# A change to a kernel

A Trainium2 kernel in raw Bass. Each change is traced through the code before it is run; then its result is given, and at the end why.

## The inputs

The reference program's inputs, by name, type and shape:

~~~text
x: float32 [8, 256, 128]
ctx_768: float32 [8, 256, 96]
L0_xattn_Wq: float32 [128, 128]
L0_xattn_Wk: float32 [128, 96]
L0_xattn_Wv: float32 [128, 96]
L0_xattn_Wo: float32 [128, 128]
L0_ffn_gate_w: float32 [128, 8]
L0_ffn_gate_b: float32 [8]
L0_ffn_sw1: float32 [1, 128, 256]
L0_ffn_sb1: float32 [1, 256]
L0_ffn_sw2: float32 [1, 128, 128]
L0_ffn_sb2: float32 [1, 128]
L0_ffn_rw1: float32 [8, 128, 256]
L0_ffn_rb1: float32 [8, 256]
L0_ffn_rw2: float32 [8, 128, 128]
L0_ffn_rb2: float32 [8, 128]
~~~

## The kernel

This version passes the check below.

~~~python
from contextlib import ExitStack
import concourse.bass as bass
from concourse import mybir
F32 = mybir.dt.float32
F32R = mybir.dt.float32r
ALU = mybir.AluOpType
ACT = mybir.ActivationFunctionType
X = mybir.AxisListType.X
P = 128
EPS = 1e-5
def xattn_moe_kernel(nc, x, ctx, wq, wk, wv, wo, gate_w, gate_b, sw1, sb1, sw2, sb2, rw1, rb1, rw2, rb2, out):
    B, S, D = x.shape
    DC = ctx.shape[2]
    E = rw1.shape[0]
    NX = E + 1
    FF = rw2.shape[1]
    IB = S // P
    CB = 2
    TC = CB * IB
    N = TC * P
    C = B // CB
    assert D == P and FF == P and N == 512 and NX % 3 == 0
    with ExitStack() as stack:
        def sb(name, shape, dt=F32):
            return stack.enter_context(nc.sbuf_tensor(name, shape, dt))
        def sem(name):
            return stack.enter_context(nc.semaphore(name))
        bank = [stack.enter_context(nc.psum_tensor(f"bank{i}", [P, 512], F32)) for i in range(8)]
        x_sb = sb("x_sb", [P, B * IB, D])
        ctx_sb = sb("ctx_sb", [P, B * IB, DC])
        wq_sb, wk_sb, wv_sb, wo_sb = sb("wq_sb", [P, D]), sb("wk_sb", [P, DC]), sb("wv_sb", [P, DC]), sb("wo_sb", [P, D])
        w1_sb = sb("w1_sb", [P, NX, 2 * FF])
        w2_sb = sb("w2_sb", [P, NX, D])
        b1_rows = sb("b1_rows", [NX, 2 * FF])
        b2_rows = sb("b2_rows", [P, D])
        sb2_col = sb("sb2_col", [P, 1])
        gate_w_sb = sb("gate_w_sb", [P, E])
        gate_b_sb = sb("gate_b_sb", [P, E])
        ident = sb("ident", [P, P])
        mean_of_partitions = sb("mean_of_partitions", [P, P])
        minus_half = sb("minus_half", [P, 8])
        descending = sb("descending", [P, E])
        pick_f = sb("pick_f", [P, E, P])
        pick = sb("pick", [P, E, P], F32R)
        wo_t = sb("wo_t", [P, D])
        qk_w = sb("qk_w", [P, DC])
        vo_w = sb("vo_w", [DC, D])
        b1_cols = sb("b1_cols", [P, 2, NX])
        w1_head, w1_rest = sb("w1_head", [P, NX, 2 * FF], F32R), sb("w1_rest", [P, NX, 2 * FF], F32R)
        b2_head, b2_rest = sb("b2_head", [P, D], F32R), sb("b2_rest", [P, D], F32R)
        gate_parts = sb("gate_parts", [P, 2, E], F32R)
        ln_stats = sb("ln_stats", [P, 2, TC, 6])
        ln_mv = sb("ln_mv", [P, 2, TC, 2])
        ln_veps = sb("ln_veps", [P, 2, TC])
        ln_rstd = sb("ln_rstd", [P, 2, TC])
        xn = sb("xn", [P, 2, TC, D])
        xn_t = sb("xn_t", [P, N])
        ctx_t = sb("ctx_t", [DC, N])
        t_sb = sb("t_sb", [DC, N])
        v_sb = sb("v_sb", [P, C, TC, D])
        sim_sq = sb("sim_sq", [P, CB])
        row_max = sb("row_max", [P, CB, IB])
        sim_stats = sb("sim_stats", [P, CB, 6])
        sim_mv = sb("sim_mv", [P, CB, 2])
        sim_avg = sb("sim_avg", [P, CB, 2])
        sim_veps = sb("sim_veps", [P, CB])
        sim_r = sb("sim_r", [P, CB])
        neg_max = sb("neg_max", [P, CB, IB])
        prob = sb("prob", [P, CB, IB, S])
        row_sum = sb("row_sum", [P, CB, IB])
        row_inv = sb("row_inv", [P, CB, IB])
        prob_t = sb("prob_t", [P, CB, IB, S])
        x1 = sb("x1", [P, B * IB, D])
        logits_part = sb("logits_part", [P, TC, E])
        logits = sb("logits", [P, TC, E])
        g_sum, g_inv = sb("g_sum", [P, TC]), sb("g_inv", [P, TC])
        g_z, g_exp, g_p = sb("g_z", [P, TC, E]), sb("g_exp", [P, TC, E]), sb("g_p", [P, TC, E])
        g_best = [sb(f"g_best{k}", [P, TC]) for k in range(2)]
        g_first = [sb(f"g_first{k}", [P, TC]) for k in range(2)]
        g_eq = [sb(f"g_eq{k}", [P, TC, E]) for k in range(2)]
        g_rank = [sb(f"g_rank{k}", [P, TC, E]) for k in range(2)]
        g_hot = [sb(f"g_hot{k}", [P, TC, E]) for k in range(2)]
        g_left, g_mask, g_cw = sb("g_left", [P, TC, E]), sb("g_mask", [P, TC, E]), sb("g_cw", [P, TC, E])
        cw_parts = sb("cw_parts", [P, TC, 2, E])
        x2_head = sb("x2_head", [P, C, N], F32R)
        x2_rest = sb("x2_rest", [P, C, N], F32R)
        cw_t = sb("cw_t", [P, N], F32R)
        cw_rows = sb("cw_rows", [E, 2, N])
        cw_all = sb("cw_all", [P, E, N])
        cw_dram = nc.dram_tensor("cw_dram", [C, E, N], F32).ap()
        silu = sb("silu", [P, 3, N])
        act = sb("act", [P, 3, N])
        out_t = sb("out_t", [P, N])
        x_in = [sem(f"x_in{c}") for c in range(C)]
        ctx_in = [sem(f"ctx_in{c}") for c in range(C)]
        attn_w_in, ffn_w_in, small_in, stored = sem("attn_w_in"), sem("ffn_w_in"), sem("small_in"), sem("stored")
        ident_ready, consts_ready, pool_order = sem("ident_ready"), sem("consts_ready"), sem("pool_order")
        w_heads, w_rests = sem("w_heads"), sem("w_rests")
        setup_ps, setup_sb = sem("setup_ps"), sem("setup_sb")
        dve_order = sem("dve_order")
        ln_var, ln_r, xn_ready = [sem("ln1_var"), sem("ln2_var")], [sem("ln1_r"), sem("ln2_r")], [sem("xn1_ready"), sem("xn2_ready")]
        xnt_ps, xnt_sb, ctxt_ps, ctxt_sb = sem("xnt_ps"), sem("xnt_sb"), sem("ctxt_ps"), sem("ctxt_sb")
        t_ps, t_ready, v_ps, v_ready = sem("t_ps"), sem("t_ready"), sem("v_ps"), sem("v_ready")
        sim_ps, simstat_sb, simavg_ps, simavg_sb = sem("sim_ps"), sem("simstat_sb"), sem("simavg_ps"), sem("simavg_sb")
        simvar_sb, simr_sb, negmax_sb = sem("simvar_sb"), sem("simr_sb"), sem("negmax_sb")
        prob_sb, probt_ps, probt_sb, attn_ps, x1_ready = sem("prob_sb"), sem("probt_ps"), sem("probt_sb"), sem("attn_ps"), sem("x1_ready")
        x2t_ps, x2_head_sb, x2_rest_sb = sem("x2t_ps"), sem("x2_head_sb"), sem("x2_rest_sb")
        lg_ps, lg_sb = sem("lg_ps"), sem("lg_sb")
        mask_sb, pick_ready = sem("mask_sb"), sem("pick_ready")
        gz_sb, gexp_sb, cw_sb, cwt_ps, cwt_sb = sem("gz_sb"), sem("gexp_sb"), sem("cw_sb"), sem("cwt_ps"), sem("cwt_sb")
        cw_out, cw_in = sem("cw_out"), [sem(f"cw_in{g}") for g in range(4)]
        a_ps, b_ps, cw_ps, silu_sb, scaled_sb = sem("a_ps"), sem("b_ps"), sem("cw_ps"), sem("silu_sb"), sem("scaled_sb")
        act_sb, y_ps = sem("act_sb"), sem("y_ps")
        out_ps, outt_sb, tok_ps, final_sb = sem("out_ps"), sem("outt_sb"), sem("tok_ps"), sem("final_sb")
        x_dram = x.rearrange("b (p i) d -> p b i d", i=IB)
        ctx_dram = ctx.rearrange("b (p i) d -> p b i d", i=IB)
        out_dram = out.rearrange("(c b) (p i) d -> c p b (i d)", i=IB, b=CB)
        def tiles(c):
            return slice(TC * c, TC * (c + 1))
        def per_token(v, shape):
            return v.unsqueeze(2).broadcast_to(shape)
        HID, CW_B, OUT_B, PROB, LATE = bank[0:3], bank[3], bank[4], bank[5:7], bank[7]
        TOKENS = [CW_B, LATE]
        def early(c):
            return bank[3:5] if c == 1 else PROB
        def average(c):
            return bank[1] if c == 1 else LATE
        GROUPS = [(0, 1), (1, 3), (3, 6), (6, NX)]
        ORDER_OF_SPLITS = 2
        CW_GROUPS = [(0, 1), (1, 2), (2, 4), (4, E)]
        def cw_group(e):
            return next(g for g, (lo, hi) in enumerate(CW_GROUPS) if lo <= e - 1 < hi)
        def splits_for(e):
            return ORDER_OF_SPLITS + (1 + next(g for g, (lo, hi) in enumerate(GROUPS) if lo <= e < hi))
        def split_list():
            yield gate_parts[:, 0, :], gate_parts[:, 1, :], gate_w_sb[:, :]
            yield b2_head[:, :], b2_rest[:, :], b2_rows[:, :]
            for lo, hi in GROUPS:
                yield w1_head[:, lo:hi, :], w1_rest[:, lo:hi, :], w1_sb[:, lo:hi, :]
        PE_AT = {'transpose_inputs': [-4, 1], 'project': [-4, 2], 'scores': [-3, 1], 'scores_average': [-1, 4], 'transpose_prob': [1, 3], 'attend': [3, 4], 'transpose_x2': [5, 4], 'router': [7, 0], 'transpose_cw': [10, 3]}
        ACT_AT = {'input_copies': [-4, 1], 'projection_copies': [-4, 1], 'exponentials': [0, 2], 'prob_copies': [2, 2], 'x2_heads': [6, 0], 'router_exp': [9, 1], 'cw_copy': [10, 1]}
        DVE_AT = {'first_statistics': [-8, 0], 'first_normalise': [-6, 0], 'statistics_0': [-4, 2], 'statistics_1': [-2, 0], 'variance': [-1, 1], 'scale': [-1, 2], 'residual': [3, 2], 'second_normalise': [4, 2], 'x2_rests': [5, 1], 'router_logits': [7, 1], 'router_select': [8, 2], 'router_weights': [9, 0]}
        POOL_AT = {'first_rstd': [-9, 1], 'scores_rstd': [-2, 0], 'second_rstd': [4, 0]}
        OPENING = {("exponentials", 1), ("transpose_prob", 1), ("prob_copies", 1), ("router_exp", 0)}
        def slot_of(c, slot):
            if c == 0:
                return slot - NX
            n = (c - 1) * NX + slot - 2
            return max(n, 0) if c >= 2 else n
        def due(table, n, place):
            return [(piece, c) for piece, (slot, where) in table.items() for c in range(C)
                    if where == place and slot_of(c, slot) == n and (piece, c) not in OPENING]
        def parts(n):
            return [(0, slice(0, N))] if n < NX * C - 1 else [(h, slice(h * N // 2, (h + 1) * N // 2)) for h in range(2)]
        def out_parts(c):
            return parts(NX * (c + 1) - 1)
        block = stack.enter_context(nc.Block())
        @block.sync
        def _(sp):
            def load_x(c):
                sp.dma_start(x_sb[:, tiles(c), :].rearrange("p (b i) d -> p b i d", i=IB),
                             x_dram[:, CB * c:CB * (c + 1)]).then_inc(x_in[c], 16)
            def load_ctx(c):
                sp.dma_start(ctx_sb[:, tiles(c), :].rearrange("p (b i) d -> p b i d", i=IB),
                             ctx_dram[:, CB * c:CB * (c + 1)]).then_inc(ctx_in[c], 16)
            load_x(0)
            for dst, src in ((wq_sb, wq), (wk_sb, wk), (wo_sb, wo), (wv_sb, wv)):
                sp.dma_start(dst[:, :], src).then_inc(attn_w_in, 16)
            load_ctx(0)
            load_x(1)
            load_ctx(1)
            sp.dma_start(b1_rows[0:1, :], sb1).then_inc(small_in, 16)
            sp.dma_start(b1_rows[1:NX, :], rb1).then_inc(small_in, 16)
            sp.dma_start(sb2_col[:, :], sb2.rearrange("a d -> d a")).then_inc(small_in, 16)
            sp.dma_start(gate_b_sb[:, :], gate_b.partition_broadcast(P)).then_inc(small_in, 16)
            sp.wait_ge(consts_ready, 1)
            sp.dma_start(b2_rows[0:E, :], rb2).then_inc(small_in, 16)
            sp.dma_start(b2_rows[E:2 * E, :], rb2).then_inc(small_in, 16)
            sp.dma_start(gate_w_sb[:, :], gate_w).then_inc(small_in, 16)
            sp.dma_start(w1_sb[:, 0, :], sw1[0]).then_inc(ffn_w_in, 16)
            sp.dma_start(w2_sb[:, 0, :], sw2[0]).then_inc(ffn_w_in, 16)
            sp.dma_start(w1_sb[:, 1:NX, :], rw1.rearrange("e d f -> d e f")).then_inc(ffn_w_in, 16)
            sp.dma_start(w2_sb[:, 1:NX, :], rw2.rearrange("e f d -> f e d")).then_inc(ffn_w_in, 16)
            for c in range(2, C):
                load_x(c)
                load_ctx(c)
            def spread_weights(c):
                sp.wait_ge(cwt_sb, c + 1)
                sp.dma_start(cw_dram[c], cw_rows[:, c % 2, :]).then_inc(cw_out, 16)
                sp.wait_ge(cw_out, 16 * c)
                for g, (lo, hi) in enumerate(CW_GROUPS):
                    if c >= 2:
                        sp.wait_ge(scaled_sb, E * (c - 1) + hi)
                    sp.dma_start(cw_all[:, lo:hi, :], cw_dram[c, lo:hi].partition_broadcast(P)).then_inc(cw_in[g], 16)
            for c in range(C):
                if c + 1 < C:
                    spread_weights(c + 1)
                if len(out_parts(c)) == 1:
                    sp.wait_ge(final_sb, c + 1)
                    sp.dma_start(out_dram[c], x1[:, tiles(c), :].rearrange("p (b i) d -> p b (i d)", i=IB)).then_inc(stored, 16)
                else:
                    for h in range(CB):
                        t = TC * c + IB * h
                        sp.wait_ge(final_sb, c + 1 + h)
                        sp.dma_start(out_dram[c, :, h], x1[:, t:t + IB, :].rearrange("p i d -> p (i d)")).then_inc(stored, 16)
            sp.wait_ge(stored, 16 * (C + 1))
        @block.gpsimd
        def _(pool):
            order = [0]
            def wait_own(ins):
                order[0] += 1
                ins.then_inc(pool_order, 1)
                pool.wait_ge(pool_order, order[0])
            def rstd(which, c):
                pool.wait_ge(ln_var[which], c + 1)
                if c >= 1:
                    pool.wait_ge(xn_ready[which], c)
                pool.tensor_tensor(ln_rstd[:, which, :], ln_veps[:, which, :], minus_half[:, 0:TC], ALU.pow).then_inc(ln_r[which], 1)
            def scores_rstd(c):
                pool.wait_ge(simvar_sb, c + 1)
                if c >= 1:
                    pool.wait_ge(prob_sb, CB * c)
                pool.tensor_tensor(sim_r[:, :], sim_veps[:, :], minus_half[:, 0:CB], ALU.pow).then_inc(simr_sb, 1)
            def split_rests(lo, hi):
                for k, (head, rest, whole) in enumerate(split_list()):
                    if lo <= k < hi:
                        pool.wait_ge(w_heads, k + 1)
                        pool.tensor_tensor(rest, whole, head.bitcast(F32), ALU.subtract).then_inc(w_rests, 1)
            wait_own(pool.memset(minus_half[:, :], -0.5))
            wait_own(pool.memset(ident[:, :], 0.0))
            pool.affine_select(out=ident[:, :], in_=ident[:, :], compare_op=ALU.not_equal, fill=1.0, base=0,
                               pattern=[[-1, P]], channel_multiplier=1).then_inc(ident_ready, 1)
            wait_own(pool.memset(b2_rows[:, :], 0.0))
            pool.memset(mean_of_partitions[:, :], 1.0 / P).then_inc(consts_ready, 1)
            rstd(0, 0)
            for k in range(E):
                pool.memset(descending[:, k:k + 1], float(E - k)).then_inc(consts_ready, 1)
            rstd(0, 1)
            pool.memset(cw_t[:, :].bitcast(F32), 0.0).then_inc(consts_ready, 1)
            wait_own(pool.memset(pick_f[:, :, :], 0.0))
            for base in (0, -E):
                wait_own(pool.affine_select(out=pick_f[:, :, :], in_=pick_f[:, :, :], compare_op=ALU.not_equal, fill=1.0,
                                            base=base, pattern=[[-1, E], [0, P]], channel_multiplier=1))
            pool.sem_inc(consts_ready, 1)
            scores_rstd(0)
            split_rests(0, 2)
            split_rests(2, 4)
            rstd(1, 0)
            scores_rstd(1)
            pieces = {"first_rstd": lambda c: rstd(0, c), "second_rstd": lambda c: rstd(1, c), "scores_rstd": scores_rstd}
            for n in range(NX * C):
                for piece, c in due(POOL_AT, n, 0):
                    pieces[piece](c)
                if n in (0, 2):
                    split_rests(4 + n // 2, 5 + n // 2)
                for piece, c in due(POOL_AT, n, 1):
                    pieces[piece](c)
        @block.scalar
        def _(scalar):
            copy = scalar.copy
            def xn_copy(c):
                scalar.wait_ge(xnt_ps, c + 1)
                if c >= 1:
                    scalar.wait_ge(t_ps, c)
                copy(xn_t[:, :], early(c)[0][:, :]).then_inc(xnt_sb, 1)
            def ctx_copy(c):
                scalar.wait_ge(ctxt_ps, c + 1)
                if c >= 1:
                    scalar.wait_ge(sim_ps, CB * c)
                copy(ctx_t[:, :], early(c)[1][0:DC, :]).then_inc(ctxt_sb, 1)
            def t_copy(c):
                scalar.wait_ge(t_ps, c + 1)
                if c >= 1:
                    scalar.wait_ge(sim_ps, CB * c)
                copy(t_sb[:, :], early(c)[0][0:DC, :]).then_inc(t_ready, 1)
            def v_copy(c):
                scalar.wait_ge(v_ps, c + 1)
                copy(v_sb[:, c].rearrange("p t d -> p (t d)"), early(c)[1][:, :]).then_inc(v_ready, 1)
            def exponentials(c):
                scalar.wait_ge(negmax_sb, c + 1)
                if c >= 1:
                    scalar.wait_ge(probt_ps, CB * c)
                    scalar.wait_ge(x1_ready, c)
                for j in range(CB):
                    for i in range(IB):
                        last = scalar.activation(prob[:, j, i, :], early(c)[j][:, i * S:(i + 1) * S], ACT.Exp,
                                                 bias=neg_max[:, j, i:i + 1], scale=sim_r[:, j:j + 1],
                                                 accum_out=row_sum[:, j, i:i + 1])
                    last.then_inc(prob_sb, 1)
            def prob_copy(m):
                j = m % CB
                scalar.wait_ge(probt_ps, m + 1)
                if m >= CB:
                    scalar.wait_ge(attn_ps, m // CB)
                copy(prob_t[:, j].rearrange("p k q -> p (k q)"), PROB[j][:, :]).then_inc(probt_sb, 1)
            def x2_heads(c):
                scalar.wait_ge(x2t_ps, c + 1)
                copy(x2_head[:, c, :], LATE[:, :]).then_inc(x2_head_sb, 1)
            def router_exp(c):
                scalar.wait_ge(gz_sb, c + 1)
                if c >= 1:
                    scalar.wait_ge(cw_sb, c)
                scalar.activation(g_exp[:, :, :], g_z[:, :, :], ACT.Exp).then_inc(gexp_sb, 1)
            def cw_copy(c):
                scalar.wait_ge(cwt_ps, c + 1)
                if c == 0:
                    scalar.wait_ge(consts_ready, 2 + E)
                    copy(cw_t[0:2 * E, :], LATE[0:2 * E, :]).then_inc(cwt_sb, 1)
                else:
                    if c >= 3:
                        scalar.wait_ge(cw_out, 16 * (c - 2))
                        scalar.wait_ge(y_ps, NX * (c - 2) + 2)
                    copy(cw_rows[:, c % 2, :], LATE[0:E, :]).then_inc(cwt_sb, 1)
            def split_heads(lo, hi):
                for k, (head, _, whole) in enumerate(split_list()):
                    if lo <= k < hi:
                        copy(head, whole).then_inc(w_heads, 1)
            def expert_silu(c, e):
                n, k = NX * c + e, e % 3
                scalar.wait_ge(a_ps, n + 1)
                if n >= 3:
                    scalar.wait_ge(act_sb, n - 2)
                for _, cols in parts(n):
                    scalar.activation(silu[:, k, cols], HID[(2 * n) % 3][:, cols], ACT.Silu, bias=b1_cols[:, 0, e:e + 1]).then_inc(silu_sb, 1)
            def out_bias(c):
                scalar.wait_ge(y_ps, NX * (c + 1) + len(out_parts(c)) - 1)
                if c >= 1:
                    scalar.wait_ge(tok_ps, c)
                for _, cols in out_parts(c):
                    scalar.activation(out_t[:, cols], OUT_B[:, cols], ACT.Identity, bias=sb2_col[:, :]).then_inc(outt_sb, 1)
            scalar.wait_ge(setup_ps, 1)
            copy(wo_t[:, :], bank[0][:, 0:D]).then_inc(setup_sb, 1)
            scalar.wait_ge(setup_ps, 2)
            copy(qk_w[:, :], bank[1][:, 0:DC]).then_inc(setup_sb, 1)
            scalar.wait_ge(setup_ps, 3)
            copy(vo_w[:, :], bank[2][0:DC, 0:D]).then_inc(setup_sb, 1)
            ctx_copy(0)
            xn_copy(0)
            v_copy(0)
            t_copy(0)
            xn_copy(1)
            ctx_copy(1)
            t_copy(1)
            v_copy(1)
            exponentials(0)
            scalar.wait_ge(small_in, 16 * 7)
            scalar.wait_ge(setup_ps, 4)
            copy(b1_cols[:, :, :].rearrange("p h e -> p (h e)"), bank[0][:, 0:2 * NX]).then_inc(setup_sb, 1)
            split_heads(0, 2)
            prob_copy(0)
            prob_copy(1)
            scalar.wait_ge(ffn_w_in, 64)
            split_heads(2, 4)
            scalar.wait_ge(consts_ready, 3 + E)
            copy(pick[:, :, :], pick_f[:, :, :]).then_inc(pick_ready, 1)
            split_heads(4, 5)
            x2_heads(0)
            exponentials(1)
            prob_copy(2)
            prob_copy(3)
            router_exp(0)
            split_heads(5, 6)
            def input_copies(c):
                xn_copy(c)
                ctx_copy(c)
            def projection_copies(c):
                t_copy(c)
                v_copy(c)
            def prob_copies(c):
                for j in range(CB):
                    prob_copy(CB * c + j)
            pieces = {"input_copies": input_copies, "projection_copies": projection_copies, "exponentials": exponentials,
                      "prob_copies": prob_copies, "x2_heads": x2_heads,
                      "router_exp": router_exp, "cw_copy": cw_copy}
            for n in range(NX * C):
                c, e = n // NX, n % NX
                if e == 2 and c >= 1:
                    out_bias(c - 1)
                for piece, k in due(ACT_AT, n, 0):
                    pieces[piece](k)
                expert_silu(c, e)
                for piece, k in due(ACT_AT, n, 1):
                    pieces[piece](k)
                for piece, k in due(ACT_AT, n, 2):
                    pieces[piece](k)
            out_bias(C - 1)
        @block.vector
        def _(dve):
            order = [0]
            def own(ins):
                order[0] += 1
                return ins.then_inc(dve_order, 1)
            def wait_own():
                dve.wait_ge(dve_order, order[0])
            def ln_statistics(which, c, src):
                for i in range(TC):
                    own(dve.bn_stats(ln_stats[:, which, i, :], src[:, TC * c + i, :]))
                wait_own()
                for i in range(TC):
                    own(dve.bn_aggr(ln_mv[:, which, i, :], ln_stats[:, which, i, :]))
                wait_own()
                if c >= 1:
                    dve.wait_ge(ln_r[which], c)
                dve.tensor_scalar(ln_veps[:, which, :], ln_mv[:, which, :, 1], EPS, None, ALU.add).then_inc(ln_var[which], 1)
            def ln_normalise(which, c, src, transposed):
                dve.wait_ge(ln_r[which], c + 1)
                if c >= 1:
                    dve.wait_ge(transposed, c)
                for i in range(TC):
                    last = dve.tensor_scalar(xn[:, which, i, :], src[:, TC * c + i, :], ln_mv[:, which, i, 0:1],
                                             ln_rstd[:, which, i:i + 1], ALU.subtract, ALU.mult)
                last.then_inc(xn_ready[which], 1)
            def scores_statistics(m):
                j = m % CB
                scores = early(m // CB)[j]
                dve.wait_ge(sim_ps, m + 1)
                if m >= CB:
                    dve.wait_ge(negmax_sb, m // CB)
                own(dve.tensor_reduce(row_max[:, j, :], scores[:, :].rearrange("p (i k) -> p i k", i=IB), X, ALU.max))
                own(dve.bn_stats(sim_stats[:, j, :], scores[:, :]))
                wait_own()
                own(dve.bn_aggr(sim_mv[:, j, :], sim_stats[:, j, :]))
            def scores_squares(c):
                wait_own()
                own(dve.tensor_tensor(sim_sq[:, :], sim_mv[:, :, 0], sim_mv[:, :, 0], ALU.mult))
                wait_own()
                dve.tensor_tensor(sim_mv[:, :, 1], sim_sq[:, :], sim_mv[:, :, 1], ALU.add).then_inc(simstat_sb, 1)
            def scores_variance(c):
                dve.wait_ge(simavg_ps, c + 1)
                dve.tensor_copy(sim_avg[:, :, :].rearrange("p j k -> p (j k)"), average(c)[:, 0:2 * CB]).then_inc(simavg_sb, 1)
                dve.wait_ge(simavg_sb, c + 1)
                own(dve.tensor_tensor(sim_sq[:, :], sim_avg[:, :, 0], sim_avg[:, :, 0], ALU.mult))
                wait_own()
                dve.scalar_tensor_tensor(sim_veps[:, :], sim_avg[:, :, 1], EPS, sim_sq[:, :],
                                         ALU.add, ALU.subtract).then_inc(simvar_sb, 1)
            def scores_scale(c):
                dve.wait_ge(simr_sb, c + 1)
                if c >= 1:
                    dve.wait_ge(prob_sb, CB * c)
                for j in range(CB):
                    last = dve.tensor_scalar(neg_max[:, j, :], row_max[:, j, :], sim_r[:, j:j + 1], -1.0, ALU.mult, ALU.mult)
                last.then_inc(negmax_sb, 1)
            def residual(c):
                dve.wait_ge(prob_sb, CB * (c + 1))
                own(dve.reciprocal(row_inv[:, :, :], row_sum[:, :, :]))
                wait_own()
                dve.wait_ge(attn_ps, c + 1)
                for i in range(TC):
                    last = dve.scalar_tensor_tensor(x1[:, TC * c + i, :], LATE[:, i * D:(i + 1) * D],
                                                    row_inv[:, i // IB, i % IB:i % IB + 1], x_sb[:, TC * c + i, :],
                                                    ALU.mult, ALU.add)
                last.then_inc(x1_ready, 1)
            def second_statistics(c):
                dve.wait_ge(x1_ready, c + 1)
                ln_statistics(1, c, x1)
            def x2_rests(c):
                dve.wait_ge(x2_head_sb, c + 1)
                dve.tensor_tensor(x2_rest[:, c, :], LATE[:, :], x2_head[:, c, :].bitcast(F32), ALU.subtract).then_inc(x2_rest_sb, 1)
            full = [P, TC, E]
            def router_logits(c):
                sums = LATE[:, 0:TC * 2 * E].rearrange("p (t h e) -> p t h e", t=TC, h=2)
                if c == 0:
                    dve.wait_ge(small_in, 16 * 7)
                dve.wait_ge(lg_ps, c + 1)
                own(dve.tensor_tensor(logits_part[:, :, :], sums[:, :, 0, :], gate_b_sb[:, :].unsqueeze(1).broadcast_to(full), ALU.add))
                wait_own()
                dve.tensor_tensor(logits[:, :, :], sums[:, :, 1, :], logits_part[:, :, :], ALU.add).then_inc(lg_sb, 1)
                dve.wait_ge(lg_sb, c + 1)
                own(dve.tensor_reduce(g_best[0][:, :], logits[:, :, :], X, ALU.max))
                wait_own()
                if c >= 1:
                    dve.wait_ge(gexp_sb, c)
                dve.tensor_tensor(g_z[:, :, :], logits[:, :, :], per_token(g_best[0][:, :], full), ALU.subtract).then_inc(gz_sb, 1)
            def router_select(c):
                for k, left in enumerate((logits, g_left)):
                    if k == 1:
                        own(dve.scalar_tensor_tensor(g_left[:, :, :], g_hot[0][:, :, :], -3.0e38, logits[:, :, :], ALU.mult, ALU.add))
                        wait_own()
                        own(dve.tensor_reduce(g_best[1][:, :], g_left[:, :, :], X, ALU.max))
                        wait_own()
                    own(dve.tensor_tensor(g_eq[k][:, :, :], left[:, :, :], per_token(g_best[k][:, :], full), ALU.is_ge))
                    wait_own()
                    own(dve.tensor_tensor(g_rank[k][:, :, :], g_eq[k][:, :, :],
                                          descending[:, :].unsqueeze(1).broadcast_to(full), ALU.mult))
                    wait_own()
                    own(dve.tensor_reduce(g_first[k][:, :], g_rank[k][:, :, :], X, ALU.max))
                    wait_own()
                    own(dve.tensor_tensor(g_hot[k][:, :, :], g_rank[k][:, :, :], per_token(g_first[k][:, :], full), ALU.is_equal))
                    wait_own()
                dve.tensor_tensor(g_mask[:, :, :], g_hot[0][:, :, :], g_hot[1][:, :, :], ALU.add).then_inc(mask_sb, 1)
            def router_weights(c):
                dve.wait_ge(gexp_sb, c + 1)
                dve.wait_ge(mask_sb, c + 1)
                own(dve.tensor_reduce(g_sum[:, :], g_exp[:, :, :], X, ALU.add))
                own(dve.tensor_tensor(g_p[:, :, :], g_exp[:, :, :], g_mask[:, :, :], ALU.mult))
                wait_own()
                own(dve.reciprocal(g_inv[:, :], g_sum[:, :]))
                wait_own()
                if c >= 1:
                    dve.wait_ge(cwt_ps, c)
                if c >= 1:
                    dve.tensor_tensor(g_cw[:, :, :], g_p[:, :, :], per_token(g_inv[:, :], full), ALU.mult).then_inc(cw_sb, 1)
                    return
                own(dve.tensor_tensor(cw_parts[:, :, 0, :].bitcast(F32R), g_p[:, :, :], per_token(g_inv[:, :], full), ALU.mult))
                own(dve.tensor_tensor(g_cw[:, :, :], g_p[:, :, :], per_token(g_inv[:, :], full), ALU.mult))
                wait_own()
                dve.tensor_tensor(cw_parts[:, :, 1, :], g_cw[:, :, :], cw_parts[:, :, 0, :], ALU.subtract).then_inc(cw_sb, 1)
            def expert_gate(c, e, between):
                n, k = NX * c + e, e % 3
                for h, cols in parts(n):
                    dve.wait_ge(silu_sb, n + 1 + h)
                    if e >= 1 and c == 0:
                        dve.wait_ge(cw_ps, e)
                        dve.tensor_tensor(silu[:, k, cols], silu[:, k, cols], CW_B[:, cols], ALU.mult).then_inc(scaled_sb, 1)
                    elif e >= 1:
                        dve.wait_ge(cw_in[cw_group(e)], 16 * c)
                        dve.tensor_tensor(silu[:, k, cols], silu[:, k, cols], cw_all[:, e - 1, cols], ALU.mult).then_inc(scaled_sb, 1)
                    if h == 0:
                        between()
                    if e >= 1:
                        dve.wait_ge(scaled_sb, E * c + e + h)
                    dve.wait_ge(b_ps, n + 1)
                    if n >= 3:
                        dve.wait_ge(y_ps, n - 2)
                    dve.scalar_tensor_tensor(act[:, k, cols], HID[(2 * n + 1) % 3][:, cols], b1_cols[:, 1, e:e + 1], silu[:, k, cols],
                                             ALU.add, ALU.mult).then_inc(act_sb, 1)
            def final(c):
                rows = x1[:, tiles(c), :].rearrange("p t d -> p (t d)")
                for h, cols in out_parts(c):
                    dve.wait_ge(tok_ps, c + 1 + h)
                    dve.tensor_tensor(rows[:, cols], TOKENS[h][:, cols], rows[:, cols], ALU.add).then_inc(final_sb, 1)
            for c in range(2):
                dve.wait_ge(x_in[c], 16)
                ln_statistics(0, c, x_sb)
                ln_normalise(0, c, x_sb, xnt_ps)
            scores_statistics(0)
            scores_statistics(1)
            scores_squares(0)
            scores_variance(0)
            scores_scale(0)
            scores_statistics(CB)
            scores_statistics(CB + 1)
            scores_squares(1)
            residual(0)
            second_statistics(0)
            scores_variance(1)
            ln_normalise(1, 0, x1, x2t_ps)
            scores_scale(1)
            x2_rests(0)
            dve.wait_ge(consts_ready, 1 + E)
            router_logits(0)
            router_select(0)
            dve.wait_ge(setup_sb, 4)
            def first_statistics(c):
                dve.wait_ge(x_in[c], 16)
                ln_statistics(0, c, x_sb)
            def attention_output(c):
                residual(c)
                second_statistics(c)
            def statistics_1(c):
                scores_statistics(CB * c + 1)
                scores_squares(c)
            pieces = {"first_statistics": first_statistics, "first_normalise": lambda c: ln_normalise(0, c, x_sb, xnt_ps),
                      "statistics_0": lambda c: scores_statistics(CB * c), "statistics_1": statistics_1,
                      "variance": scores_variance, "scale": scores_scale, "residual": attention_output,
                      "second_normalise": lambda c: ln_normalise(1, c, x1, x2t_ps), "x2_rests": x2_rests,
                      "router_logits": router_logits, "router_select": router_select, "router_weights": router_weights}
            def run(n, place):
                for piece, c in due(DVE_AT, n, place):
                    pieces[piece](c)
            for n in range(NX * C):
                c, e = n // NX, n % NX
                if e == 3 and c >= 1:
                    final(c - 1)
                run(n, 0)
                expert_gate(c, e, lambda: run(n, 1))
                run(n, 2)
            final(C - 1)
        @block.tensor
        def _(pe):
            def mm(dst, lhs, rhs, start=True, stop=True):
                return pe.matmul(dst, lhs, rhs, start=start, stop=stop, skip_group_check=True)
            def transpose_x(c):
                pe.wait_ge(xn_ready[0], c + 1)
                if c >= 2:
                    pe.wait_ge(probt_sb, CB * c - 1)
                for i in range(TC):
                    last = pe.transpose(early(c)[0][:, i * P:(i + 1) * P], xn[:, 0, i, :], ident[:, :])
                last.then_inc(xnt_ps, 1)
            def transpose_ctx(c):
                pe.wait_ge(ctx_in[c], 16)
                if c >= 2:
                    pe.wait_ge(probt_sb, CB * c)
                for i in range(TC):
                    last = pe.transpose(early(c)[1][0:DC, i * P:(i + 1) * P], ctx_sb[:, TC * c + i, :], ident[:, :])
                last.then_inc(ctxt_ps, 1)
            def project_q(c):
                pe.wait_ge(xnt_sb, c + 1)
                mm(early(c)[0][0:DC, :], qk_w[:, :], xn_t[:, :]).then_inc(t_ps, 1)
            def project_v(c):
                pe.wait_ge(ctxt_sb, c + 1)
                for i in range(TC):
                    last = mm(early(c)[1][:, i * D:(i + 1) * D], ctx_t[:, i * P:(i + 1) * P], vo_w[:, :])
                last.then_inc(v_ps, 1)
            def scores(c):
                pe.wait_ge(t_ready, c + 1)
                pe.wait_ge(ctxt_sb, c + 1)
                pe.wait_ge(v_ready, c + 1)
                for j in range(CB):
                    for i in range(IB):
                        q = (IB * j + i) * P
                        last = mm(early(c)[j][:, i * S:(i + 1) * S], t_sb[:, q:q + P], ctx_t[:, j * S:(j + 1) * S])
                    last.then_inc(sim_ps, 1)
            def scores_average(c):
                pe.wait_ge(simstat_sb, c + 1)
                if c == 0:
                    pe.wait_ge(consts_ready, 1)
                elif c == 1:
                    pe.wait_ge(setup_sb, 2)
                else:
                    pe.wait_ge(lg_sb, c)
                mm(average(c)[:, 0:2 * CB], mean_of_partitions[:, :], sim_mv[:, :, :].rearrange("p j k -> p (j k)")).then_inc(simavg_ps, 1)
            def transpose_prob(c):
                pe.wait_ge(prob_sb, CB * (c + 1))
                for j in range(CB):
                    for k in range(IB):
                        for i in range(IB):
                            last = pe.transpose(PROB[j][:, k * S + i * P:k * S + (i + 1) * P],
                                                prob[:, j, i, k * P:(k + 1) * P], ident[:, :])
                    last.then_inc(probt_ps, 1)
            def attend(c):
                pe.wait_ge(v_ready, c + 1)
                if c >= 1:
                    pe.wait_ge(cwt_sb, c)
                for j in range(CB):
                    pe.wait_ge(probt_sb, CB * c + j + 1)
                    for i in range(IB):
                        for k in range(IB):
                            last = mm(LATE[:, (IB * j + i) * D:(IB * j + i + 1) * D], prob_t[:, j, k, i * P:(i + 1) * P],
                                      v_sb[:, c, IB * j + k, :], start=k == 0, stop=k == IB - 1)
                last.then_inc(attn_ps, 1)
            def transpose_x2(c):
                pe.wait_ge(xn_ready[1], c + 1)
                pe.wait_ge(x1_ready, c + 1)
                for i in range(TC):
                    last = pe.transpose(LATE[:, i * P:(i + 1) * P], xn[:, 1, i, :], ident[:, :])
                last.then_inc(x2t_ps, 1)
            def router(c):
                pe.wait_ge(x2_head_sb, c + 1)
                pe.wait_ge(x2_rest_sb, c + 1)
                if c == 0:
                    pe.wait_ge(w_rests, 1)
                for i in range(TC):
                    for k, xs in enumerate((x2_head, x2_rest)):
                        last = mm(LATE[:, i * 2 * E:(i + 1) * 2 * E], xs[:, c, i * P:(i + 1) * P],
                                  gate_parts[:, :, :].rearrange("p h e -> p (h e)"), start=k == 0, stop=k == 1)
                last.then_inc(lg_ps, 1)
            def transpose_cw(c):
                pe.wait_ge(cw_sb, c + 1)
                pe.wait_ge(lg_sb, c + 1)
                if 2 <= c + 1 < C:
                    pe.wait_ge(simavg_sb, c + 2)
                for i in range(TC):
                    if c == 0:
                        last = pe.transpose(LATE[0:2 * E, i * P:(i + 1) * P], cw_parts[:, i].rearrange("p h e -> p (h e)"), ident[:, :])
                    else:
                        last = pe.transpose(LATE[0:E, i * P:(i + 1) * P], g_cw[:, i, :], ident[:, :])
                last.then_inc(cwt_ps, 1)
            def hidden(c, e, half):
                n = NX * c + e
                dst = HID[(2 * n + half) % 3]
                cols = slice(half * FF, (half + 1) * FF)
                if half == 0 and n >= 2:
                    pe.wait_ge(act_sb, n - 1)
                if half == 1 and n >= 1:
                    pe.wait_ge(silu_sb, n)
                mm(dst[:, :], w1_head[:, e, cols], x2_head[:, c, :], True, False)
                mm(dst[:, :], w1_head[:, e, cols], x2_rest[:, c, :], False, False)
                mm(dst[:, :], w1_rest[:, e, cols], x2_head[:, c, :], False, True).then_inc((a_ps, b_ps)[half], 1)
            def spread_cw(e):
                if e == 1:
                    pe.wait_ge(prob_sb, 2 * CB)
                    pe.wait_ge(cwt_sb, 1)
                    pe.wait_ge(pick_ready, 1)
                else:
                    pe.wait_ge(scaled_sb, e - 1)
                mm(CW_B[:, :], pick[:, e - 1, :], cw_t[:, :]).then_inc(cw_ps, 1)
            def down(n):
                c, e, k = n // NX, n % NX, n % 3
                if e == 0 and c >= 1:
                    pe.wait_ge(outt_sb, c)
                if e == 1:
                    if c == 0:
                        pe.wait_ge(w_rests, 2)
                        mm(OUT_B[:, :], b2_head[:, :], cw_t[:, :], False, False)
                        mm(OUT_B[:, :], b2_rest[:, :], cw_t[:, :], False, False)
                    else:
                        pe.wait_ge(cwt_sb, c + 1)
                        mm(OUT_B[:, :], b2_rows[0:E, :], cw_rows[:, c % 2, :], False, False)
                for h, cols in parts(n):
                    pe.wait_ge(act_sb, n + 1 + h)
                    mm(OUT_B[:, cols], w2_sb[:, e, :], act[:, k, cols], e == 0, e == NX - 1).then_inc(y_ps, 1)
            def to_tokens(c):
                pe.wait_ge(scaled_sb, E)
                if c >= 1:
                    pe.wait_ge(final_sb, c)
                if c == C - 1:
                    pe.wait_ge(cwt_sb, C)
                for h, cols in out_parts(c):
                    pe.wait_ge(outt_sb, c + 1 + h)
                    for i in range(cols.start // P, cols.stop // P):
                        last = pe.transpose(TOKENS[h][:, i * P:(i + 1) * P], out_t[:, i * P:(i + 1) * P], ident[:, :])
                    last.then_inc(tok_ps, 1)
            pe.wait_ge(ident_ready, 1)
            pe.wait_ge(attn_w_in, 64)
            pe.transpose(bank[0][:, 0:D], wo_sb[:, :], ident[:, :]).then_inc(setup_ps, 1)
            mm(bank[1][:, 0:DC], wq_sb[:, :], wk_sb[:, :]).then_inc(setup_ps, 1)
            pe.wait_ge(setup_sb, 1)
            mm(bank[2][0:DC, 0:D], wv_sb[:, :], wo_t[:, :]).then_inc(setup_ps, 1)
            transpose_ctx(0)
            transpose_x(0)
            pe.wait_ge(setup_sb, 3)
            project_v(0)
            project_q(0)
            scores(0)
            transpose_x(1)
            transpose_ctx(1)
            project_q(1)
            scores_average(0)
            project_v(1)
            scores(1)
            pe.wait_ge(small_in, 16 * 7)
            for h in range(2):
                last = pe.transpose(bank[0][:, h * NX:(h + 1) * NX], b1_rows[:, h * FF:(h + 1) * FF], ident[0:NX, 0:NX])
            last.then_inc(setup_ps, 1)
            transpose_prob(0)
            attend(0)
            scores_average(1)
            transpose_x2(0)
            router(0)
            transpose_prob(1)
            pe.wait_ge(setup_sb, 4)
            def transpose_inputs(c):
                transpose_x(c)
                transpose_ctx(c)
            def project(c):
                project_q(c)
                project_v(c)
            pieces = {"transpose_inputs": transpose_inputs, "project": project, "scores": scores,
                      "scores_average": scores_average, "transpose_prob": transpose_prob, "attend": attend,
                      "transpose_x2": transpose_x2, "router": router, "transpose_cw": transpose_cw}
            def run(n, place):
                for piece, c in due(PE_AT, n, place):
                    pieces[piece](c)
            for n in range(NX * C):
                c, e = n // NX, n % NX
                if c == 0:
                    pe.wait_ge(w_rests, splits_for(e))
                run(n, 0)
                hidden(c, e, 0)
                if e == 3 and c >= 1:
                    to_tokens(c - 1)
                run(n, 1)
                hidden(c, e, 1)
                run(n, 2)
                if c == 0 and e not in (0, 1, 3):
                    spread_cw(e)
                run(n, 3)
                if n >= 2:
                    down(n - 2)
                if c == 0 and e in (1, 3):
                    spread_cw(e)
                run(n, 4)
            down(NX * C - 2)
            down(NX * C - 1)
            to_tokens(C - 1)
_INS = ['x', 'ctx_768', 'L0_xattn_Wq', 'L0_xattn_Wk', 'L0_xattn_Wv', 'L0_xattn_Wo', 'L0_ffn_gate_w', 'L0_ffn_gate_b',
        'L0_ffn_sw1', 'L0_ffn_sb1', 'L0_ffn_sw2', 'L0_ffn_sb2', 'L0_ffn_rw1', 'L0_ffn_rb1', 'L0_ffn_rw2', 'L0_ffn_rb2']
_OUTS = [((8, 256, 128), 'float32')]
def kernel(**inputs):
    import numpy as _np
    import concourse.bacc as _bacc
    from concourse import mybir as _mybir
    from concourse.bass_utils import run_bass_kernel_spmd as _run
    nc = _bacc.Bacc("TRN2", target_bir_lowering=False, num_devices=1)
    arrays, args = {}, []
    for name in _INS:
        a = _np.ascontiguousarray(inputs[name])
        arrays[f"in_{name}_dram"] = a
        args.append(nc.dram_tensor(f"in_{name}_dram", a.shape, _mybir.dt.from_np(a.dtype), kind="ExternalInput").ap())
    for i, (shape, dtype) in enumerate(_OUTS):
        dt = _mybir.dt.from_np(_np.dtype(dtype))
        args.append(nc.dram_tensor(f"out_{i}_dram", shape, dt, kind="ExternalOutput").ap())
    xattn_moe_kernel(nc, *args)
    r = _run(nc, [arrays], core_ids=[0])
    got = tuple(r.results[0][f"out_{i}_dram"] for i in range(len(_OUTS)))
    return got[0]
~~~

## The check

Each version is built for the chip and then run in the instruction-level simulator with its race detector on. The run must end, and the outputs must be finite and agree with the reference within bounds. A version can fail by a data race, a semaphore race, a deadlock, NaN or inf, wrong values, a read of memory that it has not written, or a refusal by the build. The simulator fills memory that was never written with NaN and refuses most reads of bytes that still belong to an earlier tile.

## Change 1, to the kernel above

~~~diff
--- before.py
+++ after.py
@@ -140,7 +140,7 @@
         PE_AT = {'transpose_inputs': [-4, 1], 'project': [-4, 2], 'scores': [-3, 1], 'scores_average': [-1, 4], 'transpose_prob': [1, 3], 'attend': [3, 4], 'transpose_x2': [5, 4], 'router': [7, 0], 'transpose_cw': [10, 3]}
         ACT_AT = {'input_copies': [-4, 1], 'projection_copies': [-4, 1], 'exponentials': [0, 2], 'prob_copies': [2, 2], 'x2_heads': [6, 0], 'router_exp': [9, 1], 'cw_copy': [10, 1]}
         DVE_AT = {'first_statistics': [-8, 0], 'first_normalise': [-6, 0], 'statistics_0': [-4, 2], 'statistics_1': [-2, 0], 'variance': [-1, 1], 'scale': [-1, 2], 'residual': [3, 2], 'second_normalise': [4, 2], 'x2_rests': [5, 1], 'router_logits': [7, 1], 'router_select': [8, 2], 'router_weights': [9, 0]}
-        POOL_AT = {'first_rstd': [-9, 1], 'scores_rstd': [-2, 0], 'second_rstd': [4, 0]}
+        POOL_AT = {'first_rstd': [-9, 1], 'scores_rstd': [-1, 1], 'second_rstd': [4, 0]}
         OPENING = {("exponentials", 1), ("transpose_prob", 1), ("prob_copies", 1), ("router_exp", 0)}
         def slot_of(c, slot):
             if c == 0:
@@ -150,6 +150,8 @@
         def due(table, n, place):
             return [(piece, c) for piece, (slot, where) in table.items() for c in range(C)
                     if where == place and slot_of(c, slot) == n and (piece, c) not in OPENING]
+        def on_pool(n):
+            return n // NX >= 1 and n % NX >= 1 and n < NX * C - 1
         def parts(n):
             return [(0, slice(0, N))] if n < NX * C - 1 else [(h, slice(h * N // 2, (h + 1) * N // 2)) for h in range(2)]
         def out_parts(c):
@@ -248,9 +250,16 @@
             rstd(1, 0)
             scores_rstd(1)
             pieces = {"first_rstd": lambda c: rstd(0, c), "second_rstd": lambda c: rstd(1, c), "scores_rstd": scores_rstd}
+            def scale_silu(c, e):
+                n, k = NX * c + e, e % 3
+                pool.wait_ge(silu_sb, n + 1)
+                pool.wait_ge(cw_in[cw_group(e)], 16 * c)
+                pool.tensor_tensor(silu[:, k, :], silu[:, k, :], cw_all[:, e - 1, :], ALU.mult).then_inc(scaled_sb, 1)
             for n in range(NX * C):
                 for piece, c in due(POOL_AT, n, 0):
                     pieces[piece](c)
+                if on_pool(n):
+                    scale_silu(n // NX, n % NX)
                 if n in (0, 2):
                     split_rests(4 + n // 2, 5 + n // 2)
                 for piece, c in due(POOL_AT, n, 1):
@@ -508,11 +517,12 @@
             def expert_gate(c, e, between):
                 n, k = NX * c + e, e % 3
                 for h, cols in parts(n):
-                    dve.wait_ge(silu_sb, n + 1 + h)
+                    if not on_pool(n):
+                        dve.wait_ge(silu_sb, n + 1 + h)
                     if e >= 1 and c == 0:
                         dve.wait_ge(cw_ps, e)
                         dve.tensor_tensor(silu[:, k, cols], silu[:, k, cols], CW_B[:, cols], ALU.mult).then_inc(scaled_sb, 1)
-                    elif e >= 1:
+                    elif e >= 1 and not on_pool(n):
                         dve.wait_ge(cw_in[cw_group(e)], 16 * c)
                         dve.tensor_tensor(silu[:, k, cols], silu[:, k, cols], cw_all[:, e - 1, cols], ALU.mult).then_inc(scaled_sb, 1)
                     if h == 0:
~~~

### Trace

1. Hunks in order.
 - `POOL_AT['scores_rstd']`: `[-2, 0]` to `[-1, 1]`. Touches sim_r, simvar_sb, simr_sb and prob_sb through its place in the Pool stream.
 - New `on_pool(n)`: true for chunk >= 1, expert >= 1, n < NX*C-1.
 - New `scale_silu` on Pool: reads silu slot k and cw_all, writes silu slot k, waits silu_sb and cw_in[g], increments scaled_sb.
 - Pool loop: calls it between place 0 and the splits.
 - `expert_gate`: for on_pool(n), DVE drops its silu_sb wait, its multiply and its cw_in wait. The wait on scaled_sb stays.

2. Sizes. The output (8,256,128) gives B=8, IB=2, TC=4, C=4, N=512. `E = rw1.shape[0]` with L0_ffn_rw1 [8, 128, 256] gives E=8. `NX % 3 == 0` and the group (6, NX) fit NX=9, E=8, used here. on_pool is then true for n = 10..17, 19..26 and 28..34. n=9, 18, 27 are e=0, so they have no scaling and keep the DVE wait on silu_sb. n=35 has two halves and stays on DVE.

3. Operand legality. `pool.tensor_tensor(silu[:, k, :], silu[:, k, :], cw_all[:, e - 1, :], ALU.mult)` is fp32 [128,512], all in SBUF. The Trainium skill's PSUM page bars GpSimd from PSUM, and CW_B is read only in the c==0 branch, which remains on DVE. The in-place operand has identical input and output patterns, so each core works on its own 16 partitions. No tensor is added, so space does not change.

4. Count of scaled_sb. Chunk 0: DVE gives 1..8. Chunk 1: Pool gives 9..16; chunk 2: 17..24; chunk 3, e=1..7: 25..31. n=35: DVE gives 32 and 33. The DVE wait is E*c+e+h: n=10 waits 9, n=19 waits 17, n=34 waits 31, n=35 waits 32 then 33. Every value matches.

5. Can Pool's increment for n=10 stand in for DVE's eighth? Pool first waits silu_sb >= 11. ACT gives that after `a_ps` 11, and PE issues hidden(1,1,0) after `pe.wait_ge(act_sb, n - 1)` = 9. act_sb 9 is the gate of n=8, which followed DVE's wait for scaled_sb 8. All eight DVE increments therefore precede Pool's ninth. At the other end, DVE increments to 32 only after its own wait for 31 at n=34, and all Pool increments lie behind that. Between these, only Pool increments. The handovers close at both ends.

6. Other readers of scaled_sb. PE `spread_cw` waits at most 7, and `to_tokens` waits 8; both are chunk 0 values. SP waits `E * (c - 1) + hi`: for c=2 that is 9, 10, 12, 16; for c=3, 17, 18, 20, 24. Each means Pool has finished reading experts 1..hi of the previous chunk before the DMA overwrites cw_all. Write after read is covered by the engine that now reads.

7. Is cw_all present when Pool reads? `pool.wait_ge(cw_in[cw_group(e)], 16 * c)`. Each group gets one DMA per chunk from chunk 1, so chunk c's full count is 16c. The next DMA on the same group waits for scaled_sb, so two DMAs are never in flight on one group. Pool at n=10 waits 16, at n=19 waits 32, at n=28 waits 48. The DMA page's warning about partial counts is met.

8. silu slots. k=e%3 equals n%3. ACT writes n=13 into slot 1 after `act_sb >= n - 2` = 11, the gate of n=10. That gate waited for scaled_sb 9, hence Pool's write of slot 1. Pool reads after silu_sb 14. DVE reads after scaled_sb 12 for n=13. Pool can lead DVE by an expert, but then holds another slot. The dropped DVE wait on silu_sb is implied: scaled_sb comes after Pool's own silu_sb wait.

9. Does DVE lose an order elsewhere? HID reads wait b_ps, act writes wait y_ps, and cw_all is no longer read by DVE for these n. The pieces in `between()` carry their own waits (simavg_ps, x2_head_sb, lg_ps). Same-engine reads go through `wait_own`, simavg_sb, scaled_sb, lg_sb, mask_sb or x1_ready. None counted on the removed multiply.

10. Deadlock: Pool is now in the expert chain, so each rstd piece must not wait for a gate that needs a later scale. Slots for c>=2 are max(9(c-1)+slot-2, 0).
 - first_rstd: c=2 at n=0, c=3 at n=7. Statistics come at DVE n=0 and n=8. Pool scales nothing before n=10, so waiting into DVE n=8 is harmless; normalise is at DVE n=10 place 0.
 - second_rstd: c=1 at n=2, c=2 at n=11, c=3 at n=20, place 0, before the scale. It needs residual and statistics at DVE n=10 place 2 (c=2), which lie after gate 10 and scale 10, already issued. Residual(2) needs PE attend(2) at n=10 place 4, after down(8); that needs act_sb 9 and not scale 11. DVE normalises at n=11 place 2, after scale 11, which follows the rstd on Pool. c=3 repeats this at 19/20.
 - scores_rstd: c=2 at n=6, before any scale; c=3 at n=15 place 1.

11. The n=15 case. Pool: scale(15), then `pool.wait_ge(simvar_sb, 4)`. DVE n=15: between() runs scores_variance(3), which waits simavg_ps 4; PE gives it at n=15 place 4, after down(13), needing act_sb 14, and with lg_sb 3 from DVE n=14. DVE finished gate 14 before this, so it proceeds. Next DVE waits scaled_sb 14 (E+6), already from scale(15), gates 15, and at place 2 waits simr_sb 4. Pool gives it before scale(16). No cycle. With the old place (14, 0), Pool would have waited for the DVE n=15 variance before scale(14), while DVE needed scale(14) first. The move removes exactly that cycle.

12. Data of the moved piece. sim_r is overwritten by scores_rstd(3) after `prob_sb >= 6`, so exponentials(2), ACT n=7, have read it. DVE's scale(2) read it before negmax_sb 3, on which those exponentials waited. sim_veps is rewritten only after DVE saw simr_sb 3.

13. Other cross-engine loops. DVE x2_rests(2) in n=12 waits for ACT x2_heads at n=13 place 0, which needs PE n=12 place 4, after down(10), act_sb 11. Pool is not needed beyond scale 11. DVE statistics_0(3) at n=12 place 2 needs PE scores at n=13 place 1, where hidden waits act_sb 12. Available. SP spread(2) needs cwt_sb 3 from ACT n=17 and scaled_sb up to 16 from Pool n=17, both before Pool n=19 waits for the new weights. Chunk 3 has the same shape, at ACT n=26 and Pool n=28.

14. Weighing. The arithmetic is the same fp32 product. The riskiest new access is Pool's in-place write of silu, closed for DVE by `dve.wait_ge(scaled_sb, E * c + e + h)`; the riskiest count is the DVE-to-Pool handover of scaled_sb, closed by `pe.wait_ge(act_sb, n - 1)`. No fault was found, so a pass is expected, with some residue for the detector's view of two incrementing engines.

Verdict before the run: it passes the check (chance of passing: 90 in 100).

### Result

The version passed the check. It also gave the right result on a Trainium2 chip.

## Why change 1 passed

A near version deadlocked:

~~~text
DeadlockException: Deadlock detected!
simulate(): machine quiescent with 40 timeline(s) still parked — deadlock:
  core 0 I-1597: parked on SemWait { wait: SyncWait { sync_type: semaphore, id: 168, ant_name: Some("act_sb"), wait_mode: sem_ge_imm, wait_value: Some(15), wait_reg: None }, receive_overhead_ns: 29 }
  core 0 I-1618: parked on DeviceA
~~~

From that version to this one:

~~~diff
--- before.py
+++ after.py
@@ -141,5 +141,5 @@
         ACT_AT = {'input_copies': [-4, 1], 'projection_copies': [-4, 1], 'exponentials': [0, 2], 'prob_copies': [2, 2], 'x2_heads': [6, 0], 'router_exp': [9, 1], 'cw_copy': [10, 1]}
         DVE_AT = {'first_statistics': [-8, 0], 'first_normalise': [-6, 0], 'statistics_0': [-4, 2], 'statistics_1': [-2, 0], 'variance': [-1, 1], 'scale': [-1, 2], 'residual': [3, 2], 'second_normalise': [4, 2], 'x2_rests': [5, 1], 'router_logits': [7, 1], 'router_select': [8, 2], 'router_weights': [9, 0]}
-        POOL_AT = {'first_rstd': [-9, 1], 'scores_rstd': [-2, 0], 'second_rstd': [4, 0]}
+        POOL_AT = {'first_rstd': [-9, 1], 'scores_rstd': [-1, 1], 'second_rstd': [4, 0]}
         OPENING = {("exponentials", 1), ("transpose_prob", 1), ("prob_copies", 1), ("router_exp", 0)}
         def slot_of(c, slot):
~~~

The change puts Pool into the expert chain, so any Pool wait ahead of `scale_silu` can stop DVE. The tightest place is `scores_rstd(3)`, which waits `simvar_sb` 4. DVE produces that in `scores_variance(3)`, inside `between()` of n=15, so after gate 14.

In this version `'scores_rstd': [-1, 1]` puts the piece at n = 18-3 = 15, place 1, behind `scale_silu` of n=15. Gate 14 already has `scaled_sb` 13, so DVE reaches the variance. PE supplies `simavg_ps` 4 at n=15 place 4, and Pool answers before its scaling of n=16, so DVE's wait for `simr_sb` 4 at n=15 place 2 is met.

The near version has `[-2, 0]`: n = 18-4 = 14, place 0, ahead of the scaling of n=14. Pool waits for the variance; DVE waits `scaled_sb` 8+5 = 13 in gate 14, which only Pool's scaling gives. `act_sb` stays at 14. The printed wait for 15 is likely PE's `pe.wait_ge(act_sb, n - 1)` in `hidden` for n=16; the message names neither the engine nor the Pool and DVE waits.

The rule comes from the code: each engine's block runs its waits in program order, so a wait may not precede the increment on which its own producer depends.

The trace in hindsight. One clause of step 3 is too wide: `CW_B` is read in the c==0 branch of the multiply, but `final` also reads it through `TOKENS`, and `early(1)` covers the same bank; none of these reads is on Pool, so the conclusion stands. Step 11 decided the case: it placed the moved piece at n=15 behind the scaling, and described the cycle of the old place, (14, 0), with which the near version's deadlock agrees. Recounted, `scaled_sb` 13 for gate 14, 14 for gate 15, and the handovers at 8 to 9 and 31 to 32 in steps 4 and 5 hold. Step 2 has E=8; a stop at `act_sb` 15 agrees with 2*9-4 = 14 for the old place. The pass settles step 14's doubt about the detector and two engines incrementing `scaled_sb`. The second result given is a right output on the chip as well.

To carry over. When work in a per-expert chain moves to another engine, work out the slot and place of every piece already in that engine's stream, and check that none waits for something its consumer produces only after the moved work of that trip.
